# A change to a kernel

A Trainium2 kernel in raw Bass. Each change is traced through the code before it is run; then its result is given, and at the end why.

## The inputs

The reference program's inputs, by name, type and shape:

~~~text
L0_attn_u: float32 [8, 512, 512]
L0_attn_in_proj_w: float32 [2368, 512]
L0_attn_conv_w: float32 [1280, 4]
L0_attn_conv_b: float32 [1280]
L0_attn_dt_bias: float32 [64]
L0_attn_A_log: float32 [64]
L0_attn_D: float32 [64]
L0_attn_norm_weight: float32 [1024]
L0_attn_out_proj_w: float32 [512, 1024]
L0_ffn_gate_up_packed: int32 [2816, 64]
L0_ffn_gate_up_scales: float16 [4, 2816]
L0_ffn_down_packed: int32 [512, 176]
L0_ffn_down_scales: float16 [11, 512]
~~~

## The kernel

This version passes the check below. Parts that the changes do not touch are left out, as marked.

~~~python
from contextlib import ExitStack
import numpy as np
import concourse.bass as bass
from concourse import mybir
ALU = mybir.AluOpType
ACT = mybir.ActivationFunctionType
AX = mybir.AxisListType
F32 = mybir.dt.float32
F16 = mybir.dt.float16
BF16 = mybir.dt.bfloat16
I32 = mybir.dt.int32
U16 = mybir.dt.uint16
RMAX = bass.bass_isa.ReduceOp.max
P = 128
NB = 8
L = 512
DM = 512
KT = DM // P
DI = 1024
CT = DI // P
NH = 64
HD = DI // NH
NS = 128
NP = NH // 2
CH = 64
NC = L // CH
NG = 4
LH = L // 2
SLOTS = NC * NG
TT = L // P
TAPS = 4
IN_COLS = NH + 2 * NS + 2 * DI
# ... lines 33 to 38 stand in the diff
W_BLOCKS = [(0, NH + 2 * NS)] + [(NH + 2 * NS + i * 4 * P, 4 * P) for i in range(2 * DI // (4 * P))]
W_NEEDED = {"dt": 1, "x0": 2, "x4": 3, "z0": 4, "z4": 5}
DT_STEPS = 25
# ... lines 42 to 56 left out
IN_COL = {"dt": 0, "B": NH, "C": NH + NS}
IN_COL |= {f"x{i}": NH + 2 * NS + i * P for i in range(CT)}
IN_COL |= {f"z{i}": NH + 2 * NS + DI + i * P for i in range(CT)}
def need(eng, sem, value):
    if isinstance(value, int) and value <= 0:
        return
    eng.wait_ge(sem, value)
def banks_of(uses):
    return [i % 2 for i in range(len(uses))]
class Stage:
    def __init__(self, kind, b):
        self.kind = kind
        self.scan = b if kind != "pro" else None
        self.proj = {"pro": 0, "body": b + 1, "last": None}[kind]
        uses = {"pro": PRO_USES, "body": BODY_USES, "last": LAST_USES}
        uses = {k: u + [(SLOTS, name) for name in TAIL[k] if name[0] not in "ae" and name != "q3"] for k, u in uses.items()}
        self.uses, self.tail = uses[kind], TAIL[kind]
        pro, body = [[banks_of(uses[k]).count(i) for i in range(2)] for k in ("pro", "body")]
        self.base = [0, 0] if kind == "pro" else [b * body[i] + pro[i] for i in range(2)]
    def bank(self, name):
        at = [u for _, u in self.uses].index(name)
# ... lines 78 to 83 left out
        return Stage("pro", 0) if isinstance(self.scan, int) and self.scan == 0 else Stage("body", self.scan - 1)
    def last_z(self):
# ... lines 86 to 91 stand in the diff
    def step(self, ins, then=None):
        self.k += 1
        ins.then_inc(self.sem, 1)
        self.eng.wait_ge(self.sem, self.base + self.k)
        if then:
            then(self.eng)
    def end(self):
        assert self.k == self.per, (self.k, self.per)
def build(nc, u_t, u_tok, w_in_t, conv_w, conv_b, dt_bias, a_log, d_skip, norm_w, w_out_t,
          gu_words, gu_scales, dn_words, dn_scales, all_scales, c_sel, c_rhs, c_lhs, c_dec, c_ident, c_mask,
          c_shift, out, nb=NB):
    ctx = ExitStack()
    with ctx:
        def sem(name):
            return ctx.enter_context(nc.semaphore(name))
        cs_dram = nc.dram_tensor("cs_dram", [nb, 3 * NH, L], BF16, kind="Internal")
# ... lines 108 to 123 left out
        up_factor, dn_in_scale, down_undo = scal[:, 2:3], scal[:, 3:4], scal[:, 6:7]
# ... lines 125 to 191 left out
        fw_hi = sb("fw_hi", [P, 2, DEC], F16)
        fw_lo = sb("fw_lo", [P, 2, DEC], F16)
        p1.close()
        rooms = [(xs, k * XB_COLS) for k in range(KT - 1)] + [(pre, (CT - 1) * L)]
        w_xb, w_z = [[t[:, :, :].rearrange("p a b -> p (a b)")[:, at:at + n] for t, at in places]
                     for n, places in ((XB_COLS, rooms), (DI, [(zg, k * DI) for k in range(KT)]))]
        assert (KT - 1) * XB_COLS <= CT * L and XB_COLS <= 3 * L
        def w_src(k, col, n):
            return w_xb[k][:, col:col + n] if col < XB_COLS else w_z[k][:, col - XB_COLS:col - XB_COLS + n]
        p2 = ExitStack()
        def sb2(name, shape, dt=F32):
            return p2.enter_context(nc.sbuf_tensor(name, shape, dt))
        gu_w = sb2("gu_w", [P, KT, 2 * FI], F16)
# ... lines 205 to 220 stand in the diff
        junk = sb2("junk", [P, DM])
        ss2 = sb2("ss2", [P, 2])
        ms2 = sb2("ms2", [P, 2])
        ri2 = sb2("ri2", [P, 2])
        rk2 = sb2("rk2", [P, 2])
# ... lines 226 to 232 stand in the diff
        ps_d = [bank("ps_d0"), bank("ps_d1")]
        ps_t, ps_s, ps_yd, ps_yo = bank("ps_t"), bank("ps_s"), bank("ps_yd"), bank("ps_yo")
# ... lines 235 to 252 left out
        x1_out = [sem("x1_out0"), sem("x1_out1")]
# ... lines 254 to 300 left out
        xh_done = sem("xh_done")
        xl_done = sem("xl_done")
        gs_in = sem("gs_in")
        gs_done = sem("gs_done")
        gu_full = sem("gu_full")
        act_read = sem("act_read")
        dve_read = sem("dve_read")
        part_done = sem("part_done")
        sg_done = sem("sg_done")
        hf_done = sem("hf_done")
        hh_done = sem("hh_done")
        hl_done = sem("hl_done")
        dn_full = sem("dn_full")
        ss_done = sem("ss_done")
        ms_done = sem("ms_done")
        ri_done = sem("ri_done")
        o_chain = sem("o_chain")
        rs_done = sem("rs_done")
        o_done = sem("o_done")
        out_out = [sem("out_out0"), sem("out_out1")]
        W_STEPS = KT + 2
        N_GW = 16 * (W_STEPS + 3)
# ... lines 323 to 329 stand in the diff
        SLICE_G, SLICE_D = 2 * FI // NB, DM // NB
        assert SLICE_G == DEC and FT * SLICE_D == 2 * DEC
        fw_units = [("g", i) for i in range(KT)] + [("d", i) for i in range(2)]
        DECODE_AT = {"body": {21: [(0, 0), (0, 1)], 25: [(0, 2), (0, 3)], 27: [(1, 0), (1, 1)], 29: [(1, 2), (1, 3)]},
# ... lines 334 to 340 stand in the diff
        @block.sync
        def _(sp):
            def load_u(b, wait):
                if wait:
                    need(sp, u_hi_done, b * KT)
                    settled(sp)
                    need(sp, u_lo_done, b * KT)
                    settled(sp)
                    need(sp, u_max, b)
                    settled(sp)
                sp.dma_start(u32[:, :, :], u_t.rearrange("(k p) t -> p k t", p=P)[:, :, bass.ds(b * L, L)])\
                  .then_inc(u_in, 16)
            def store_parts(b):
                sp.wait_ge(dt_dve, (b + 1) * DT_STEPS)
                settled(sp)
# ... lines 356 to 403 left out
            def load_res(b, tt):
                need(sp, x1_out[tt % 2], b * 32 + 16 * (tt // 2))
                settled(sp)
                sp.dma_start(res[:, tt % 2, :], u_tok[bass.ds(b * L + tt * P, P), :]).then_inc(res_in[tt % 2], 16)
            def store_x1(b, tt):
                sp.wait_ge(x1_done, b * TT + tt + 1)
                settled(sp)
                sp.dma_start(x1_dram[bass.ds(b * L + tt * P, P), :], res[:, tt % 2, :]).then_inc(x1_out[tt % 2], 16)
            def load_fw(b, k):
# ... lines 413 to 422 left out
                for dst, src in loads:
                    sp.dma_start(dst, src).then_inc(fw_in[k % 2], 16)
            def store_fw(b, k):
# ... lines 426 to 428 left out
                if kind == "g":
                    sp.dma_start(gu_dram[i][:, bass.ds(b * SLICE_G, DEC)], fw_hi[:, k % 2, :]).then_inc(fw_out[k % 2], 16)
# ... lines 431 to 451 left out
            def load_weights(step):
                if step < KT:
                    cols = slice(0, SLICE_G * (nb - 1))
                    sp.dma_start(gu_w[:, step, cols], gu_dram[step][:, cols]).then_inc(gw_in, 16)
                else:
                    part, cols = step - KT, slice(0, SLICE_D * (nb - 1))
                    sp.dma_start((dn_hi, dn_lo)[part][:, :, cols], dn_dram[part][:, :, cols]).then_inc(gw_in, 16)
            def load_last_slices():
                cols = slice(SLICE_G * (nb - 1), SLICE_G * nb)
                sp.dma_start(gu_w[:, :, cols], gu_dram.rearrange("k p n -> p k n")[:, :, cols]).then_inc(gw_in, 16)
                cols = slice(SLICE_D * (nb - 1), SLICE_D * nb)
                for part in range(2):
                    sp.dma_start((dn_hi, dn_lo)[part][:, :, cols], dn_dram[part][:, :, cols]).then_inc(gw_in, 16)
            def load_xa(f):
                need(sp, tr_full, f * KT)
                settled(sp)
                sp.dma_start(xa[:, :, :], x1_dram[bass.ds(f * L, L), :].rearrange("(t p) n -> p t n", p=P)).then_inc(xa_in, 16)
            def ahead(st, n):
# ... lines 470 to 476 left out
                if n == 2 + W_STEPS:
                    for k in range(2):
                        sp.wait_ge(x1_out[k], 32)
# ... lines 480 to 528 left out
            for dst, src in small:
                sp.dma_start(dst, src).then_inc(small_in, 16)
            for k in range(KT):
                sp.dma_start(w_z[k], w_in_t[k * P:(k + 1) * P, XB_COLS:IN_COLS]).then_inc(w_z_in[k], 16)
            for dst, src in later:
                if src.dtype == U16:
                    src = src.bitcast(BF16)
                sp.dma_start(dst, src).then_inc(const_in, 16)
# ... lines 537 to 542 left out
            with sp.Fori(1, nb - 1) as i:
                body(Stage("body", i))
            body(Stage("last", nb - 1))
            for k in range(2):
                sp.wait_ge(x1_out[k], nb * 32)
            def load_xr(f, tt):
# ... lines 549 to 569 stand in the diff
        def _(pe):
            mm, tr = nc.tensor.matmul, nc.tensor.transpose
            def project(st, name):
# ... lines 573 to 580 left out
                col, m = IN_COL[name], (NH if name == "dt" else P)
                passes = [(w_hi, u_hi), (w_hi, u_lo), (w_lo, u_hi)]
                for k in range(KT):
                    for j, (w, u) in enumerate(passes):
# ... lines 585 to 587 left out
            def square_sum(st, tt):
                pe.wait_ge(sum_chain, (st.scan * NC + 2 * tt + 2) * 3)
                if tt == TT - 1:
                    pe.wait_ge(y1_done, (st.scan + 1) * 7)
                    mm(ps_yo[:, 0:1], ssum[:, tt * P:(tt + 1) * P], ones[:, :], start=True, stop=True).then_inc(q3_full, 1)
# ... lines 593 to 664 left out
            def turn(f, tiles):
                pe.wait_ge(xa_in, 16 * (f + 1))
                for i in tiles:
                    need(pe, xl_done, f * KT + i - 1)
                    for t in range(TT):
                        last = tr(ps_t2[i % 2][:, t * P:(t + 1) * P], xa[:, t, i * P:(i + 1) * P], ident[:, :])
                    last.then_inc(tr_full, 1)
# ... lines 672 to 688 left out
            def tail(st):
                if st.kind == "last":
                    pe.wait_ge(e_done, nb * SLOTS)
                    turn(0, range(KT))
                for name in st.tail:
                    if name[0] == "a":
                        aux(st.proj, 0, int(name[1]))
                    elif name[0] == "e":
# ... lines 697 to 703 left out
            pe.wait_ge(w_out_done, 1)
            body(Stage("body", 0))
# ... lines 706 to 749 stand in the diff
            for name in ("o2", "o3"):
                bk, _, full = end.bank(name)
                pe.wait_ge(in_free[bk], full)
# ... lines 753 to 762 stand in the diff
            def split_hi(b, before, tiles):
                act.wait_ge(u_scale, (b + 1) * 5)
# ... lines 765 to 767 left out
                for k in tiles:
                    ac(u_hi[:, k, :], u32[:, k, :], ACT.Identity, scale=uscale[:, 0:1]).then_inc(u_hi_done, 1)
            def take_dt(st):
# ... lines 771 to 773 left out
                for h in range(2):
                    last = ac(dta[h * NH:(h + 1) * NH, :], ps_in[bk][0:NH, h * LH:(h + 1) * LH], ACT.Identity,
                              bias=dtbias[:, 0:1], scale=uundo[0:NH, 0:1])
                last.then_inc(in_free[bk], 1)
            def exp_dt(b):
                act.wait_ge(dt_dve, b * DT_STEPS + 1)
                ac(dtb[:, :], dtb[:, :], ACT.Exp).then_inc(dt_act, 1)
            def exp_cs(b):
                act.wait_ge(dt_dve, b * DT_STEPS + 17)
                need(act, e_out, b * E_OUT)
                ac(ecs[:, :], dte[:, :], ACT.Exp).then_inc(ecs_done, 1)
                ac(ends[:, :], dte[:, CH - 1:LH:CH], ACT.Exp).then_inc(ends_done, 1)
            def ln_dt(b):
                act.wait_ge(dt_dve, b * DT_STEPS + 15)
                ac(dtc[:, :], dta[:, :], ACT.Ln).then_inc(dt_act, 1)
# ... lines 789 to 795 left out
            def silu_all(st):
# ... lines 797 to 802 left out
                ac(bc[:, :, :], pre[:, 0:2, :], ACT.Silu).then_inc(silu_done, 1)
                for h in range(2):
                    ac(xs[:, 4 * h:4 * h + 4, :], pre[:, 2 + 4 * h:6 + 4 * h, :], ACT.Silu).then_inc(silu_done, 1)
            def take_z(st, name):
# ... lines 807 to 814 left out
                ac(zg[:, int(name[1]), :], ps_in[bk][:, :], ACT.Silu, scale=uundo[:, 0:1]).then_inc(in_free[bk], 1)
# ... lines 816 to 838 left out
            def square(b, c):
                act.wait_ge(gate_done, b * NC + c + 1)
                need(act, sum_chain, (b * NC + c) * 3)
                ac(sq[:, :, :], zg[:, :, c * CH:(c + 1) * CH], ACT.Square).then_inc(sq_done, 1)
            def exp_group(b, n):
# ... lines 844 to 846 left out
                ac(decay[:, n % NG, :, :].rearrange("p a b -> p (a b)"), ps_d[n % 2][:, :], ACT.Exp).then_inc(e_done, 1)
            def body(st):
                b = st.scan
                for n in range(SLOTS):
# ... lines 851 to 861 left out
                        exp_dt(st.proj)
                    if st.proj is not None and n == 20:
# ... lines 864 to 879 stand in the diff
                    order.remove("z3")
                    order.insert(order.index("z4"), "z3")
                for name in order:
# ... lines 883 to 887 left out
                    elif name[0] == "a":
                        aux(st.proj, 0, int(name[1]))
                    elif name[0] == "e":
                        exp_group(st.proj, int(name[1]))
                    elif name[0] == "z":
                        take_z(st, name)
            def weights_hi(block):
                col, n = W_BLOCKS[block]
                for k in range(KT):
                    ac(w_hi[:, k, col:col + n], w_src(k, col, n), ACT.Identity, scale=w_in_scale).then_inc(w_hi_done, 1)
            act.wait_ge(small_in, N_SMALL)
            ac(aneg[:, :], aneg[:, :], ACT.Exp).then_inc(pro_act, 1)
# ... lines 900 to 921 left out
            tail(pro)
            body(Stage("body", 0))
# ... lines 924 to 977 stand in the diff
            def measure_u(b):
                dve.wait_ge(u_in, (b + 1) * 16)
                need(dve, u_all, b)
                v.tensor_reduce(umax[:, :], u32[:, :, :], AX.XY, ALU.max, apply_absolute_value=True).then_inc(u_max, 1)
            def scale_u(b, before):
                ch = Chain(dve, u_scale, 5, b)
# ... lines 984 to 995 left out
            def split_lo(b, tiles):
                for k in tiles:
                    dve.wait_ge(u_hi_done, b * KT + k + 1)
                    v.scalar_tensor_tensor(u_lo[:, k, :], u32[:, k, :], uscale[:, 0:1], u_hi[:, k, :],
                                           ALU.mult, ALU.subtract).then_inc(u_lo_done, 1)
# ... lines 1001 to 1056 left out
            def decode(b, k, part):
# ... lines 1058 to 1075 left out
                elif kind == "d":
                    need(dve, fw_out[k % 2], b * FW_DMA + 16 * (k // 2))
                    ch.step(v.tensor_copy(fw_hi[:, k % 2, :], fw_w[:, :]))
                    v.tensor_tensor(fw_lo[:, k % 2, :], fw_w[:, :], fw_hi[:, k % 2, :], ALU.subtract).then_inc(fw_done, 1)
# ... lines 1080 to 1087 left out
            def add_state(b, c, h2):
                def part(ap):
# ... lines 1090 to 1092 left out
                if c == 0:
                    need(dve, yo_full, b * 7)
                    v.tensor_copy(part(state[:, :]), new).then_inc(s_add, 1)
                else:
                    dve.wait_ge(sd_done, b * 6 + c)
                    dve.wait_ge(yo_full, b * 7 + c)
                    v.tensor_tensor(part(state[:, :]), new, part(state_d[:, :]), ALU.add).then_inc(s_add, 1)
            def flat(ap):
                return ap.rearrange("p a b -> p (a b)")
            def y_before(b, c):
                if c > 0:
# ... lines 1104 to 1110 left out
                    v.tensor_tensor(y[:, c % 2, :, :], y[:, c % 2, :, :], yoff[:, :, :], ALU.add).then_inc(y2_done, 1)
            def y_all(b, c):
# ... lines 1113 to 1115 left out
                v.tensor_tensor(flat(y[:, c % 2, :, :]), ps_yd[:, :], flat(y[:, c % 2, :, :]), ALU.add).then_inc(y_done, 1)
            def mean_square(st, tt):
# ... lines 1118 to 1124 left out
                v.tensor_scalar(msv[:, tt:tt + 1], src[:, 0:1], 1.0 / DI, 1e-5, ALU.mult, ALU.add).then_inc(free, 1)
            def norm_tile(st, tt):
# ... lines 1127 to 1134 left out
                v.scalar_tensor_tensor(res[:, i, :], ps_in[bk][:, :], rinv[:, tt:tt + 1], res[:, i, :],
                                       ALU.mult, ALU.add).then_inc(in_free[bk], 1)
                dve.wait_ge(in_free[bk], full)
                ch.step(v.bn_stats(bn[:, i, :], res[:, i, :]), settled)
                ch.step(v.bn_aggr(mv[:, i, :], bn[:, i, :]))
                v.tensor_scalar(mv[:, i, 1:2], mv[:, i, 1:2], 1e-5, None, ALU.add).then_inc(ln_chain, 1)
            def norm_tile_end(st, tt):
                b, i = st.scan, tt % 2
                dve.wait_ge(rstd_done, b * TT + tt + 1)
                v.tensor_scalar(res[:, i, :], res[:, i, :], mv[:, i, 0:1], rstd[:, i:i + 1],
                                ALU.subtract, ALU.mult).then_inc(x1_done, 1)
            def use_in(st, slot):
                for name in st.at(slot):
                    if name in CONV_TILES:
                        taps(st, name)
                    elif name[0] == "q":
                        mean_square(st, int(name[1]))
                    elif name[0] == "o":
# ... lines 1153 to 1162 stand in the diff
                mixing(b, 0)
                mixing(b, 1)
                for n in range(SLOTS):
# ... lines 1166 to 1191 left out
                    for k, part in DECODE_AT[st.kind].get(n, []):
                        decode(b, k, part)
                y_all(b, NC - 1)
                norm_tile_end(st, TT - 2)
# ... lines 1196 to 1202 stand in the diff
                                    ALU.mult, ALU.mult).then_inc(gs_done, 1)
                use_in(st, SLOTS)
# ... lines 1205 to 1207 left out
                for k in DECODE_LATE[st.kind]:
                    for part in range(4):
                        decode(b, k, part)
            ch = Chain(dve, pro_dve, W_SCALED, 0)
# ... lines 1212 to 1240 left out
            def weights_lo(block):
                col, n = W_BLOCKS[block]
                for k in range(KT):
                    dve.wait_ge(w_hi_done, KT * block + k + 1)
                    v.scalar_tensor_tensor(w_lo[:, k, col:col + n], w_src(k, col, n), w_in_scale,
                                           w_hi[:, k, col:col + n], ALU.mult, ALU.subtract).then_inc(w_lo_done, 1)
# ... lines 1247 to 1270 left out
            last.then_inc(w_out_done, 1)
            body(Stage("body", 0))
# ... lines 1273 to 1308 stand in the diff
                v.tensor_scalar(ms2[:, i:i + 1], ss2[:, i:i + 1], 1.0 / DM, 1e-6, ALU.mult, ALU.add).then_inc(ms_done, 1)
            def residual(f, tt):
                i = tt % 2
                ch = Chain(dve, o_chain, 20, f)
                ch.k = 5 * tt
                dve.wait_ge(ri_done, f * TT + tt + 1)
                ch.step(v.tensor_scalar(rk2[:, i:i + 1], ri2[:, i:i + 1], down_undo, None, ALU.mult))
# ... lines 1316 to 1321 stand in the diff
            def normed(f, tt):
                i = tt % 2
# ... lines 1324 to 1347 stand in the diff
            def reduce_u(b):
                pool.wait_ge(u_max, b + 1)
                need(pool, u_scale, b * 5)
                settled(pool)
                g_.partition_all_reduce(umax_all[:, :], umax[:, :], P, RMAX).then_inc(u_all, 1)
            def to_end(b, n):
# ... lines 1354 to 1358 left out
                pairs = slice(g * CT, (g + 1) * CT)
                g_.tensor_tensor(xend[:, pairs, :], xpad[:, c % 2, pairs, :],
# ... lines 1361 to 1373 left out
            def gate(st, c):
# ... lines 1375 to 1379 left out
                g_.tensor_tensor(zg[:, :, t], y[:, c % 2, :, :], zg[:, :, t], ALU.mult).then_inc(gate_done, 1)
# ... lines 1381 to 1388 left out
            def root(st, tt):
# ... lines 1390 to 1394 left out
                g_.tensor_tensor(rinv[:, tt:tt + 1], msv[:, tt:tt + 1], half[:, :], ALU.pow).then_inc(rinv_done, 1)
            def ln_root(b, tt):
                pool.wait_ge(ln_chain, b * 12 + 3 * tt + 3)
                g_.tensor_tensor(rstd[:, tt % 2:tt % 2 + 1], mv[:, tt % 2, 1:2], half[:, :], ALU.pow).then_inc(rstd_done, 1)
            def body(st):
# ... lines 1400 to 1420 left out
                gate(st, NC - 1)
# ... lines 1422 to 1426 left out
            g_.memset(xpad[:, :, :, :], 0.0).then_inc(pro_pool, 1)
            reduce_u(0)
            pool.wait_ge(pro_dve, MAXES_READY)
            g_.partition_all_reduce(maxes_all[:, :], maxes[:, :], P, RMAX).then_inc(pro_pool, 1)
            reduce_u(1)
            body(Stage("body", 0))
# ... lines 1433 to 1454 stand in the diff
                g_.tensor_tensor(ri2[:, i:i + 1], ms2[:, i:i + 1], half[:, :], ALU.pow).then_inc(ri_done, 1)
            def root_of_var(f, tt):
# ... lines 1457 to 1473 stand in the diff
    import concourse.bacc as bacc
    from concourse.bass_utils import run_bass_kernel_spmd
# ... lines 1476 to 1481 left out
    args.append(nc.dram_tensor("out", [NB * L, DM], F32, kind="ExternalOutput").ap())
    build(nc, *args)
    result = run_bass_kernel_spmd(nc, [arrays], core_ids=[0])
    return result.results[0]["out"].reshape(NB, L, DM)
def lay_out(u, w_in, conv_w, conv_b, dt_bias, a_log, d, norm_w, w_out, gu, gu_s, dn, dn_s):
# ... lines 1487 to 1491 left out
    zs, xb, ds = w_in[:DI], w_in[DI:2 * DI + 2 * NS], w_in[2 * DI + 2 * NS:]
# ... lines 1493 to 1536 left out
~~~

## The check

Each version is built for the chip and then run in the instruction-level simulator with its race detector on. The run must end, and the outputs must be finite and agree with the reference within bounds. A version can fail by a data race, a semaphore race, a deadlock, NaN or inf, wrong values, a read of memory that it has not written, or a refusal by the build. The simulator fills memory that was never written with NaN and refuses most reads of bytes that still belong to an earlier tile.

## Change 1, to the kernel above

~~~diff
--- before.py
+++ after.py
@@ -33,6 +33,10 @@
 FI = 1408
 FT = FI // P
 GU_SCALES = KT * 2 * FI // P
+GU_ORDER = [("g", 0), ("g", 2), ("u", 0), ("u", 2), ("g", 1), ("g", 3), ("u", 1), ("u", 3)]
+UE = len(GU_ORDER)
+UNITS = FT * UE
+TILE_UNITS = UNITS // TT
 ALL_SCALES = GU_SCALES + FT * DM // P
 MAXES_READY, W_SCALED = 2, 6
 XB_COLS = NH + 2 * NS + DI
@@ -86,6 +90,34 @@
         found = [self.bank(f"z{i}") for i in (CT - 2, CT - 1)]
         assert found[0][0] != found[1][0]
         return [(bk, full) for bk, _, full in found]
+class Period:
+    def __init__(self, f, par, at):
+        self.f, self.d, self.par = f, f - 1, par
+        self.gate, self.down, self.older, self.next = at < NB, 1 <= at <= NB, at >= 2, at + 1 < NB
+        self.first = at == 0
+    def tiles(self, u, lag):
+        at = u - lag
+        if self.older and at == 0:
+            return [(self.d - 1, TT - 1)]
+        if self.down and at > 0 and at % TILE_UNITS == 0:
+            return [(self.d, at // TILE_UNITS - 1)]
+        return []
+    def index(self, m):
+        return self.f * FT + m
+    def buf(self, m):
+        return (self.par + m) % 2
+    def hidden(self, m):
+        if m == 0:
+            return (1 - self.par, FT - 1) if self.down else None
+        return (self.par, m - 1) if self.gate else None
+def periods(eng, run):
+    for at in range(2):
+        run(Period(at, at, at))
+    with eng.Fori(1, NB // 2 - 1) as i:
+        for par in range(2):
+            run(Period(2 * i + par, par, 2 + par))
+    for at in range(NB - 2, NB + 2):
+        run(Period(at, at % 2, at))
 class Chain:
     def __init__(self, eng, sem, per, b):
         self.eng, self.sem, self.per, self.base, self.k = eng, sem, per, b * per, 0
@@ -205,16 +237,16 @@
         dn_hi = sb2("dn_hi", [P, FT, DM], F16)
         dn_lo = sb2("dn_lo", [P, FT, DM], F16)
         xa = sb2("xa", [P, TT, DM])
-        xt_hi = sb2("xt_hi", [P, KT, L], F16)
-        xt_lo = sb2("xt_lo", [P, KT, L], F16)
+        xt_hi0 = sb2("xt_hi0", [P, KT, L], F16)
+        xt_lo0 = sb2("xt_lo0", [P, KT, L], F16)
         gs16 = sb2("gs16", [P, KT, 2 * FT], F16)
         gs = sb2("gs", [P, KT, 2 * FT])
         gate_sum = sb2("gate_sum", [P, 2, L])
         up_sum = sb2("up_sum", [P, 2, L])
         gate_part = sb2("gate_part", [P, 2, L])
         up_part = sb2("up_part", [P, 2, L])
-        h_hi = sb2("h_hi", [P, FT, L], F16)
-        h_lo = sb2("h_lo", [P, FT, L], F16)
+        h_hi0 = sb2("h_hi0", [P, FT, L], F16)
+        h_lo0 = sb2("h_lo0", [P, FT, L], F16)
         sg = sb2("sg", [P, 2, L])
         hf = sb2("hf", [P, 2, L])
         xr = sb2("xr", [P, 2, DM])
@@ -226,7 +258,12 @@
         bn2 = sb2("bn2", [P, 2, 6])
         mv2 = sb2("mv2", [P, 2, 2])
         rs2 = sb2("rs2", [P, 2])
+        xt_hi1 = sb2("xt_hi1", [P, KT, L], F16)
+        xt_lo1 = sb2("xt_lo1", [P, KT, L], F16)
+        h_hi1 = sb2("h_hi1", [P, FT, L], F16)
+        h_lo1 = sb2("h_lo1", [P, FT, L], F16)
         p2.close()
+        xt_hi, xt_lo, h_hi, h_lo = (xt_hi0, xt_hi1), (xt_lo0, xt_lo1), (h_hi0, h_hi1), (h_lo0, h_lo1)
         def bank(name):
             return ctx.enter_context(nc.psum_tensor(name, [P, 512], F32))
         ps_in = [bank("ps_in0"), bank("ps_in1")]
@@ -323,7 +360,9 @@
         FW_DMA, FW_STEPS = 16 * 4, 4 * KT + 6 * 2
         def fw_dmas(k):
             return 16 * (k // 2 + 1) + 16 * (k >= KT)
-        GU_ORDER = [("g", 0), ("g", 1), ("u", 0), ("u", 1), ("g", 2), ("u", 2), ("g", 3), ("u", 3)]
+        TURN_AT = [12 + TILE_UNITS * i for i in range(KT)]
+        TILE_MMS = 3 * FT
+        assert UNITS % TT == 0 and 2 * TILE_MMS == 3 * TILE_UNITS
         N_SMALL, N_CONST = 16 * 5, 16 * 17
         PARTS_OUT = 16 * 18
         E_OUT, EBC_IN = 16 * 8, 16 * 8
@@ -334,7 +373,7 @@
                      "last": {n: [(n // 4, n % 4)] for n in range(24)}}
         DECODE_LATE = {"body": [2, 3, 4, 5], "last": []}
         ps_t2, ps_n = ps_d, [ps_yd, ps_yo]
-        ps_gu = [ps_yd] + ps_d + ps_in + [ps_t, ps_s, ps_yo]
+        ps_gu = ps_in + [ps_t, ps_s]
         block = ctx.enter_context(nc.Block())
         def settled(eng):
             eng.sem_inc(passed, 1)
@@ -549,21 +588,25 @@
                 need(sp, out_out[tt % 2], f * 32 + 16 * (tt // 2))
                 settled(sp)
                 sp.dma_start(xr[:, tt % 2, :], x1_dram[bass.ds(f * L + tt * P, P), :]).then_inc(xr_in[tt % 2], 16)
-            def ffn(f, last):
-                load_xr(f, 0)
-                load_xr(f, 1)
-                if not last:
-                    load_xa(f + 1)
-                for tt in range(TT):
-                    sp.wait_ge(o_done, f * TT + tt + 1)
-                    settled(sp)
-                    sp.dma_start(out[bass.ds(f * L + tt * P, P), :], xr[:, tt % 2, :]).then_inc(out_out[tt % 2], 16)
-                    if tt < 2:
-                        load_xr(f, tt + 2)
-            ffn(0, False)
-            with sp.Fori(1, nb - 1) as f:
-                ffn(f, False)
-            ffn(nb - 1, True)
+            def store_out(f, tt):
+                sp.wait_ge(o_done, f * TT + tt + 1)
+                settled(sp)
+                sp.dma_start(out[bass.ds(f * L + tt * P, P), :], xr[:, tt % 2, :]).then_inc(out_out[tt % 2], 16)
+            def ffn(p):
+                if p.next:
+                    load_xa(p.f + 1)
+                if p.down:
+                    load_xr(p.d, 0)
+                if p.older:
+                    store_out(p.d - 1, TT - 1)
+                if p.down:
+                    load_xr(p.d, 1)
+                if p.down:
+                    for tt in range(TT - 1):
+                        store_out(p.d, tt)
+                        if tt < TT - 2:
+                            load_xr(p.d, tt + 2)
+            periods(sp, ffn)
             for k in range(2):
                 sp.wait_ge(out_out[k], nb * 32)
         @block.tensor
@@ -706,44 +749,41 @@
             with pe.Fori(1, nb - 1) as i:
                 body(Stage("body", i))
             body(Stage("last", nb - 1))
-            def gate_up(f):
-                pe.wait_ge(xh_done, (f + 1) * KT)
-                pe.wait_ge(xl_done, (f + 1) * KT)
-                for m in range(FT):
-                    for e, (which, g) in enumerate(GU_ORDER):
-                        need(pe, act_read if e < 4 else dve_read, (f * FT + m - 1) * 4 + e % 4 + 1)
-                        if m == 0 and e in (0, 7):
-                            need(pe, o_chain, (f * TT - (2 if e == 0 else 1)) * 5 + 2)
-                        col = (FI if which == "u" else 0) + m * P
-                        for j, x in enumerate((xt_hi, xt_lo)):
-                            last = mm(ps_gu[e][:, :], gu_w[:, g, col:col + P], x[:, g, :], start=(j == 0), stop=(j == 1))
-                        last.then_inc(gu_full, 1)
-            def turn_next(f, last, tiles):
-                if not last:
-                    pe.wait_ge(act_read, (f + 1) * FT * 4 - 1)
-                    turn(f + 1, tiles)
-            def down(f, final):
-                for tt in range(TT):
-                    if tt == 1:
-                        turn_next(f, final, (2, 3))
-                    if tt == 0:
-                        pe.wait_ge(act_read, (f + 1) * FT * 4 - 3)
-                    if tt == 1:
-                        pe.wait_ge(dve_read, (f + 1) * FT * 4)
-                    need(pe, o_chain, (f * TT + tt - 1) * 5 - 3)
-                    t = slice(tt * P, (tt + 1) * P)
-                    for k in range(FT):
-                        if tt == 0:
-                            pe.wait_ge(hh_done, f * FT + k + 1)
-                            pe.wait_ge(hl_done, f * FT + k + 1)
-                        for j, (h, w) in enumerate(((h_hi, dn_hi), (h_hi, dn_lo), (h_lo, dn_hi))):
-                            last = mm(ps_n[tt % 2][:, :], h[:, k, t], w[:, k, :],
-                                      start=(k == 0 and j == 0), stop=(k == FT - 1 and j == 2))
+            def gate_up(p, u):
+                m, e = divmod(u, UE)
+                which, g = GU_ORDER[e]
+                need(pe, dve_read if e % 2 else act_read, p.f * (UNITS // 2) + (u - len(ps_gu)) // 2 + 1)
+                col = (FI if which == "u" else 0) + m * P
+                for j, x in enumerate((xt_hi, xt_lo)):
+                    last = mm(ps_gu[u % len(ps_gu)][:, :], gu_w[:, g, col:col + P], x[p.par][:, g, :],
+                              start=(j == 0), stop=(j == 1))
+                last.then_inc(gu_full, 1)
+            def down(p, at):
+                d, par = p.d, 1 - p.par
+                tt, step = divmod(at, TILE_MMS)
+                k, j = divmod(step, 3)
+                if step == 0:
+                    need(pe, o_chain, (d * TT + tt - 2) * 5 + 2)
+                if tt == 0 and j == 0:
+                    pe.wait_ge(hh_done, d * FT + k + 1)
+                    pe.wait_ge(hl_done, d * FT + k + 1)
+                h, w = ((h_hi, dn_hi), (h_hi, dn_lo), (h_lo, dn_hi))[j]
+                last = mm(ps_n[tt % 2][:, :], h[par][:, k, tt * P:(tt + 1) * P], w[:, k, :],
+                          start=(step == 0), stop=(step == TILE_MMS - 1))
+                if step == TILE_MMS - 1:
                     last.then_inc(dn_full, 1)
-            def ffn(f, last):
-                gate_up(f)
-                turn_next(f, last, (0, 1))
-                down(f, last)
+            def ffn(p):
+                if p.gate:
+                    pe.wait_ge(xh_done, (p.f + 1) * KT)
+                    pe.wait_ge(xl_done, (p.f + 1) * KT)
+                for u in range(UNITS):
+                    if p.gate:
+                        gate_up(p, u)
+                    if p.down:
+                        for at in range(3 * u // 2, 3 * (u + 1) // 2):
+                            down(p, at)
+                    if p.next and u in TURN_AT:
+                        turn(p.f + 1, [TURN_AT.index(u)])
             end = Stage("last", nb - 1)
             pe.wait_ge(t_free, nb * NC * NA)
             pe.wait_ge(s_add, nb * 14)
@@ -753,10 +793,7 @@
             pe.wait_ge(y_done, nb * NC)
             pe.wait_ge(q3_free, nb)
             pe.wait_ge(gw_in, N_GW)
-            ffn(0, False)
-            with pe.Fori(1, nb - 1) as f:
-                ffn(f, False)
-            ffn(nb - 1, True)
+            periods(pe, ffn)
         @block.scalar
         def _(act):
             ac = nc.scalar.activation
@@ -864,16 +901,16 @@
                         exp_cs(st.proj)
                         ln_dt(st.proj)
                 tail(st)
-            def turn(f, tiles):
+            def turn(f, par, tiles):
                 for i in tiles:
                     act.wait_ge(tr_full, f * KT + i + 1)
                     if i == 0:
-                        need(act, gu_full, f * FT * 8)
-                    ac(xt_hi[:, i, :], ps_t2[i % 2][:, :], ACT.Copy, scale=1024.0).then_inc(xh_done, 1)
+                        need(act, gu_full, (f - 1) * UNITS)
+                    ac(xt_hi[par][:, i, :], ps_t2[i % 2][:, :], ACT.Copy, scale=1024.0).then_inc(xh_done, 1)
             def tail(st):
                 if st.kind == "last":
                     act.wait_ge(dt_dve, nb * DT_STEPS)
-                    turn(0, range(KT))
+                    turn(0, 0, range(KT))
                     square(st.scan, NC - 1)
                 order = list(st.tail)
                 if "z3" in order:
@@ -924,54 +961,61 @@
             with act.Fori(1, nb - 1) as i:
                 body(Stage("body", i))
             body(Stage("last", nb - 1))
-            def read(f, m, e, dst):
+            def read(p, u):
+                m, e = divmod(u, UE)
                 which, g = GU_ORDER[e]
-                act.wait_ge(gu_full, (f * FT + m) * 8 + e + 1)
+                at, i = p.index(m), p.buf(m)
+                act.wait_ge(gu_full, p.f * UNITS + u + 1)
+                if e == 0:
+                    dst = gate_sum
+                    need(act, sg_done, at - 1)
+                elif e == 2:
+                    dst = up_sum
+                    need(act, hf_done, at - 1)
+                elif e == 4:
+                    dst = gate_part
+                    need(act, part_done, (at - 2) * 2 + 1)
+                else:
+                    dst = up_part
+                    need(act, part_done, (at - 1) * 2)
                 ch = (FT if which == "u" else 0) + m
-                ac(dst[:, m % 2, :], ps_gu[e][:, :], ACT.Identity, scale=gs[:, g, ch:ch + 1]).then_inc(act_read, 1)
-            def hidden(f, first):
-                for m in range(FT + 2):
-                    at = f * FT + m
-                    if m < FT:
-                        need(act, sg_done, at - 1)
-                        read(f, m, 0, gate_sum)
-                        need(act, part_done, (at - 2) * 2 + 1)
-                        read(f, m, 1, gate_part)
-                        need(act, hf_done, at - 1)
-                        read(f, m, 2, up_sum)
-                        need(act, part_done, (at - 1) * 2)
-                        read(f, m, 3, up_part)
-                    if m == 1 and first:
-                        for k in range(2):
-                            act.wait_ge(x1_out[k], nb * 32)
-                    if 1 <= m <= FT:
-                        act.wait_ge(dve_read, (at - 1) * 4 + 3)
-                        need(act, hf_done, at - 2)
-                        ac(sg[:, (m - 1) % 2, :], gate_sum[:, (m - 1) % 2, :], ACT.Silu).then_inc(sg_done, 1)
-                    if m >= 2:
-                        act.wait_ge(hf_done, at - 1)
-                        if m == 2:
-                            need(act, dn_full, f * TT)
-                        ac(h_hi[:, m - 2, :], hf[:, (m - 2) % 2, :], ACT.Copy).then_inc(hh_done, 1)
-            def squares(f, last):
-                for tt in range(TT):
-                    if tt == 1 and not last:
-                        turn(f + 1, (2, 3))
-                    act.wait_ge(dn_full, f * TT + tt + 1)
-                    need(act, ms_done, f * TT + tt - 1)
-                    need(act, ss_done, f * TT + tt)
-                    ac(junk[:, :], ps_n[tt % 2][:, :], ACT.Square, scale=down_undo,
-                       accum_out=ss2[:, tt % 2:tt % 2 + 1]).then_inc(ss_done, 1)
-            def ffn(f, first, last):
-                hidden(f, first)
-                if not last:
-                    turn(f + 1, (0, 1))
-                squares(f, last)
+                ac(dst[:, i, :], ps_gu[u % len(ps_gu)][:, :], ACT.Identity, scale=gs[:, g, ch:ch + 1]).then_inc(act_read, 1)
+            def silu(p, m):
+                at, i = p.index(m) - 1, p.buf(m - 1)
+                act.wait_ge(part_done, at * 2 + 1)
+                need(act, hf_done, at - 1)
+                ac(sg[:, i, :], gate_sum[:, i, :], ACT.Silu).then_inc(sg_done, 1)
+            def hidden_hi(p, m):
+                at, i = p.index(m) - 1, p.buf(m - 1)
+                par, k = p.hidden(m)
+                act.wait_ge(hf_done, at + 1)
+                if m == 1:
+                    need(act, dn_full, (p.f - 1) * TT)
+                ac(h_hi[par][:, k, :], hf[:, i, :], ACT.Copy).then_inc(hh_done, 1)
+            def squares(d, tt):
+                act.wait_ge(dn_full, d * TT + tt + 1)
+                need(act, ms_done, d * TT + tt - 1)
+                need(act, ss_done, d * TT + tt)
+                ac(junk[:, :], ps_n[tt % 2][:, :], ACT.Square, scale=down_undo,
+                   accum_out=ss2[:, tt % 2:tt % 2 + 1]).then_inc(ss_done, 1)
+            def ffn(p):
+                for u in range(UNITS):
+                    m, e = divmod(u, UE)
+                    if p.gate and e % 2 == 0:
+                        read(p, u)
+                    if e == 2 and p.hidden(m):
+                        if p.first and m == 1:
+                            for k in range(2):
+                                act.wait_ge(x1_out[k], nb * 32)
+                        silu(p, m)
+                    if e == 6 and p.hidden(m):
+                        hidden_hi(p, m)
+                    for d, tt in p.tiles(u, 0):
+                        squares(d, tt)
+                    if p.next and u - 2 in TURN_AT:
+                        turn(p.f + 1, 1 - p.par, [TURN_AT.index(u - 2)])
             act.wait_ge(gs_done, 1)
-            ffn(0, True, False)
-            with act.Fori(1, nb - 1) as f:
-                ffn(f, False, False)
-            ffn(nb - 1, False, True)
+            periods(act, ffn)
         @block.vector
         def _(dve):
             v = nc.vector
@@ -1153,10 +1197,10 @@
                         if int(name[1]) == TT - 1:
                             mean_square(st, TT - 1)
                         norm_tile(st, int(name[1]))
-            def turn(f, tiles):
+            def turn(f, par, tiles):
                 for i in tiles:
                     dve.wait_ge(xh_done, f * KT + i + 1)
-                    v.scalar_tensor_tensor(xt_lo[:, i, :], ps_t2[i % 2][:, :], 1024.0, xt_hi[:, i, :],
+                    v.scalar_tensor_tensor(xt_lo[par][:, i, :], ps_t2[i % 2][:, :], 1024.0, xt_hi[par][:, i, :],
                                            ALU.mult, ALU.subtract).then_inc(xl_done, 1)
             def body(st):
                 b = st.scan
@@ -1196,7 +1240,7 @@
                 use_in(st, SLOTS - 1)
                 if st.kind == "last":
                     dve.wait_ge(parts_out, nb * PARTS_OUT)
-                    turn(0, range(KT))
+                    turn(0, 0, range(KT))
                     dve.wait_ge(gs_in, 16)
                     v.tensor_scalar(gs[:, :, 0:FT], gs16[:, :, 0:FT], 2.0 ** -10, None, ALU.mult)
                     v.tensor_scalar(gs[:, :, FT:2 * FT], gs16[:, :, FT:2 * FT], up_factor, inv2[:, 1:2],
@@ -1273,36 +1317,22 @@
             with dve.Fori(1, nb - 1) as i:
                 body(Stage("body", i))
             body(Stage("last", nb - 1))
-            def read(f, m, e):
+            def read(p, u):
+                m, e = divmod(u, UE)
                 which, g = GU_ORDER[e]
-                at = f * FT + m
-                dve.wait_ge(gu_full, at * 8 + e + 1)
-                if g == 2:
-                    dve.wait_ge(part_done, at * 2 + 1 + (which == "u"))
-                else:
-                    dve.wait_ge(dve_read, at * 4 + e - 5)
-                acc = (up_sum if which == "u" else gate_sum)[:, m % 2, :]
+                dve.wait_ge(gu_full, p.f * UNITS + u + 1)
+                dve.wait_ge(act_read, p.f * (UNITS // 2) + u // 2 + 1)
+                acc = {1: gate_sum, 3: up_sum, 5: gate_part, 7: up_part}[e][:, p.buf(m), :]
                 ch = (FT if which == "u" else 0) + m
-                v.scalar_tensor_tensor(acc, ps_gu[e][:, :], gs[:, g, ch:ch + 1], acc, ALU.mult, ALU.add)\
+                v.scalar_tensor_tensor(acc, ps_gu[u % len(ps_gu)][:, :], gs[:, g, ch:ch + 1], acc, ALU.mult, ALU.add)\
                     .then_inc(dve_read, 1)
-            def hidden(f, first):
-                for m in range(FT + 1):
-                    if m < FT:
-                        read(f, m, 4)
-                        read(f, m, 5)
-                    if m == 1 and not first:
-                        normed(f - 1, TT - 1)
-                    if m >= 1:
-                        at = f * FT + m - 1
-                        dve.wait_ge(dve_read, at * 4 + 4)
-                        dve.wait_ge(sg_done, at + 1)
-                        need(dve, hh_done, at - 1)
-                        need(dve, hl_done, at - 1)
-                        v.tensor_tensor(hf[:, (m - 1) % 2, :], up_sum[:, (m - 1) % 2, :], sg[:, (m - 1) % 2, :],
-                                        ALU.mult).then_inc(hf_done, 1)
-                    if m < FT:
-                        read(f, m, 6)
-                        read(f, m, 7)
+            def hidden(p, m):
+                at, i = p.index(m) - 1, p.buf(m - 1)
+                dve.wait_ge(sg_done, at + 1)
+                dve.wait_ge(part_done, at * 2 + 2)
+                need(dve, hh_done, at - 1)
+                need(dve, hl_done, at - 1)
+                v.tensor_tensor(hf[:, i, :], up_sum[:, i, :], sg[:, i, :], ALU.mult).then_inc(hf_done, 1)
             def mean_square2(f, tt):
                 i = tt % 2
                 dve.wait_ge(ss_done, f * TT + tt + 1)
@@ -1316,6 +1346,10 @@
                 dve.wait_ge(xr_in[i], f * 32 + 16 * (tt // 2) + 16)
                 ch.step(v.scalar_tensor_tensor(xr[:, i, :], ps_n[i][:, :], rk2[:, i:i + 1], xr[:, i, :],
                                                ALU.mult, ALU.add))
+            def spread(f, tt):
+                i = tt % 2
+                ch = Chain(dve, o_chain, 20, f)
+                ch.k = 5 * tt + 2
                 ch.step(v.bn_stats(bn2[:, i, :], xr[:, i, :]), settled)
                 ch.step(v.bn_aggr(mv2[:, i, :], bn2[:, i, :]))
                 v.tensor_scalar(mv2[:, i, 1:2], mv2[:, i, 1:2], 1e-5, None, ALU.add).then_inc(o_chain, 1)
@@ -1324,24 +1358,24 @@
                 dve.wait_ge(rs_done, f * TT + tt + 1)
                 v.tensor_scalar(xr[:, i, :], xr[:, i, :], mv2[:, i, 0:1], rs2[:, i:i + 1],
                                 ALU.subtract, ALU.mult).then_inc(o_done, 1)
-            def norms(f, last):
-                for tt in range(TT):
-                    if tt == 1 and not last:
-                        turn(f + 1, (2, 3))
-                    mean_square2(f, tt)
-                    residual(f, tt)
-                    if tt < TT - 1:
-                        normed(f, tt)
-            def ffn(f, first, last):
-                hidden(f, first)
-                if not last:
-                    turn(f + 1, (0, 1))
-                norms(f, last)
-            ffn(0, True, False)
-            with dve.Fori(1, nb - 1) as f:
-                ffn(f, False, False)
-            ffn(nb - 1, False, True)
-            normed(nb - 1, TT - 1)
+            def ffn(p):
+                for u in range(UNITS):
+                    m, e = divmod(u, UE)
+                    if p.gate and e % 2 == 1:
+                        read(p, u)
+                    if e == 5 and p.hidden(m):
+                        hidden(p, m)
+                    for d, tt in p.tiles(u, 3):
+                        mean_square2(d, tt)
+                    for d, tt in p.tiles(u, 7):
+                        residual(d, tt)
+                    for d, tt in p.tiles(u, 9):
+                        spread(d, tt)
+                    for d, tt in p.tiles(u, 13):
+                        normed(d, tt)
+                    if p.next and u - 5 in TURN_AT:
+                        turn(p.f + 1, 1 - p.par, [TURN_AT.index(u - 5)])
+            periods(dve, ffn)
         @block.gpsimd
         def _(pool):
             g_ = nc.gpsimd
@@ -1433,22 +1467,17 @@
             with pool.Fori(1, nb - 1) as i:
                 body(Stage("body", i))
             body(Stage("last", nb - 1))
-            def hidden(f, first):
-                for m in range(FT + 2):
-                    at = f * FT + m
-                    if m < FT:
-                        for i, (to, part) in enumerate(((gate_sum, gate_part), (up_sum, up_part))):
-                            pool.wait_ge(act_read, at * 4 + 2 * i + 2)
-                            g_.tensor_tensor(to[:, m % 2, :], to[:, m % 2, :], part[:, m % 2, :], ALU.add)\
-                                .then_inc(part_done, 1)
-                    if m == 0 and not first:
-                        root_of_var(f - 1, TT - 1)
-                    if m >= 2:
-                        pool.wait_ge(hh_done, at - 1)
-                        if m == 2:
-                            need(pool, dn_full, f * TT)
-                        g_.tensor_tensor(h_lo[:, m - 2, :], hf[:, (m - 2) % 2, :], h_hi[:, m - 2, :], ALU.subtract)\
-                            .then_inc(hl_done, 1)
+            def add_part(p, m, to, part, i):
+                at, buf = p.index(m), p.buf(m)
+                pool.wait_ge(dve_read, at * 4 + 3 + i)
+                g_.tensor_tensor(to[:, buf, :], to[:, buf, :], part[:, buf, :], ALU.add).then_inc(part_done, 1)
+            def hidden_lo(p, m):
+                at, i = p.index(m) - 1, p.buf(m - 1)
+                par, k = p.hidden(m)
+                pool.wait_ge(hh_done, at + 1)
+                if m == 1:
+                    need(pool, dn_full, (p.f - 1) * TT)
+                g_.tensor_tensor(h_lo[par][:, k, :], hf[:, i, :], h_hi[par][:, k, :], ALU.subtract).then_inc(hl_done, 1)
             def root_of_y(f, tt):
                 i = tt % 2
                 pool.wait_ge(ms_done, f * TT + tt + 1)
@@ -1457,17 +1486,20 @@
                 i = tt % 2
                 pool.wait_ge(o_chain, f * 20 + 5 * tt + 5)
                 g_.tensor_tensor(rs2[:, i:i + 1], mv2[:, i, 1:2], half[:, :], ALU.pow).then_inc(rs_done, 1)
-            def ffn(f, first):
-                hidden(f, first)
-                for tt in range(TT):
-                    root_of_y(f, tt)
-                    if tt < TT - 1:
-                        root_of_var(f, tt)
-            ffn(0, True)
-            with pool.Fori(1, nb - 1) as f:
-                ffn(f, False)
-            ffn(nb - 1, False)
-            root_of_var(nb - 1, TT - 1)
+            def ffn(p):
+                for u in range(UNITS):
+                    m, e = divmod(u, UE)
+                    for d, tt in p.tiles(u, 3):
+                        root_of_y(d, tt)
+                    for d, tt in p.tiles(u, 11):
+                        root_of_var(d, tt)
+                    if p.gate and e == 5:
+                        add_part(p, m, gate_sum, gate_part, 0)
+                    if p.gate and e == 7:
+                        add_part(p, m, up_sum, up_part, 1)
+                    if e == 7 and p.hidden(m):
+                        hidden_lo(p, m)
+            periods(pool, ffn)
 def kernel(L0_attn_u, L0_attn_in_proj_w, L0_attn_conv_w, L0_attn_conv_b, L0_attn_dt_bias, L0_attn_A_log,
            L0_attn_D, L0_attn_norm_weight, L0_attn_out_proj_w, L0_ffn_gate_up_packed, L0_ffn_gate_up_scales,
            L0_ffn_down_packed, L0_ffn_down_scales):
~~~

### Trace

1. Hunks in order.
- Constants: GU_ORDER pairs g0/g2 and g1/g3. UE=8, UNITS=88, TILE_UNITS=22.
- `Period` and `periods`: indices f, d=f-1, parity, tile schedule.
- SBUF: second copies xt_hi1, xt_lo1, h_hi1, h_lo1 after `rs2`.
- TURN_AT=[12,34,56,78], TILE_MMS=33, ps_gu cut to ps_in0, ps_in1, ps_t, ps_s.
- SP: xa, xr and out DMAs reordered (xa_in, xr_in, out_out, o_done).
- PE: gate_up, down and turn interleaved (gu_full, dn_full, tr_full).
- ACT: even e reads, silu, h_hi, squares, turn.
- DVE: odd e reads, hf, mean square, residual, spread, normed, turn.
- Pool: part sums, h_lo, roots.

2. Period coverage. The prologue runs f=0,1. `eng.Fori(1, NB // 2 - 1)` gives i=1,2, so f=2,3,4,5. The end runs at=6..9. At 8, gate is false and d=7. At 9 only `older` is true, with d-1=7. Tile lists: at u-lag=22,44,66 tiles 0,1,2 of d; tile 3 comes at 0 of the next period. Periods 1..9 thus give all 32 tiles once. `2 * i + par` puts the integer on the left of the loop value; no printed line shows that form failing.

3. Space. The new buffers take 2*4096 + 2*11264 = 30720 bytes per partition. The visible p2 buffers were about 115 KB, so p2 becomes about 146 KB. The persistent part is in left-out lines, so the total cannot be formed; against the about 208 KiB that the Trainium skill's SBUF page gives as usable there is much room for it. Older p2 names keep their offsets because the new ones stand last.

4. Who still uses the bytes under the new buffers? The first writer is ACT at period 0, u=14, into xt_hi1. At u=10 ACT has already waited `x1_out[k], nb * 32` and, in silu, `part_done` 1, so Pool is past phase one. gu_full places PE past its `gw_in` wait. DVE writes xt_lo1 only after xh_done. h_hi1 and h_lo1 come in period 1. Closed by the u=10 waits for what is printed.

5. Gate/up banks. Unit u uses bank u%4, even for ACT, odd for DVE. PE waits for `p.f * 44 + (u - 4)//2 + 1`. u=4 in f=0: act_read 1, the read of u=0. u=0 in f=2: 87, the 43rd even read of f=1, u=84, the same bank. u=3 in f=2: dve_read 88, the read of u=87. Negative or zero integers are skipped by `need`; those banks were drained by the phase-one waits on in_free, t_free and s_add. Each bank has one reader, so no ACT/DVE pair meets.

6. Sums. e0/e1 build gate_sum (groups 0,2), e2/e3 up_sum, e4/e5 gate_part (1,3), e6/e7 up_part. DVE waits act_read u//2+1: u=1 needs the first, u=7 the fourth. Pool waits dve_read at*4+3 for gate (e1,e5 done) and +4 for up. Both results are complete, and `part_done` counts two per m. Does the reordered GU_ORDER break a scale? Both matmul and scale index the same g; that settles it.

7. Double buffers of the sums. For index at, ACT rewrites gate_sum after sg_done at-1 (silu of at-2), up_sum after hf_done at-1, gate_part after part_done 2(at-2)+1, up_part after 2(at-1). All name the former user of that half. `buf` is (par+m)%2, and f*11+m has that parity, also across m=0.

8. Hidden values. Silu waits part_done 2at+1 and hf_done at-1. DVE hf waits sg_done at+1, part_done 2at+2, hh/hl at-1. ACT h_hi waits hf_done at+1, and Pool h_lo waits hh_done at+1. At m=0 `hidden` returns (1-par, 10), the last k of d. Reuse of h[par] by f waits at m=1 on dn_full (f-1)*4, which is all of down(f-2). For f=2 that is 4, finished in period 1. Safe.

9. Down. The ranges 3u//2 to 3(u+1)//2 cover 0..131; tile 0 ends at u=21, tile 3 at u=87. k=10 of tile 0 is at step 30, u=20; its h comes from ACT u=6 and Pool u=7. PE only needs reads through u=16 for gate unit 20, so no cycle. Bank tt%2 waits `(d*TT+tt-2)*5+2`, the residual two tiles back. That residual followed ri_done, hence ms_done, hence ss_done, so ACT had finished with the bank too. Gate pairs, the down group and transposes use disjoint banks; PSUM `start` clears only its own 2 KiB bank, as the Trainium skill's PSUM page states, so the open down group keeps its bits.

10. Transposes. PE tile i waits xl_done f'*4+i-1, which frees ps_d[i%2]. ACT i=0 waits gu_full (f'-1)*88: the xt copy being overwritten was last read in period f'-2. DVE reads the bank only after xh_done. SP reloads xa for f+1 after tr_full (f+1)*4, all transposes of f. Positions 12, 14, 17 and the last 78, 80, 83 lie inside the period.

11. Norm pipeline deadlock test. Middle tile at 44: ACT squares u=44, DVE mean u=47, Pool root u=47, DVE residual u=51, spread u=53, Pool u=55, normed u=57. Pool at 47 runs the root before add_part and needs DVE's u=47 work, which needs Pool's earlier part at most. At u=53 DVE hidden(6) needs Pool's e7 at u=47, already earlier. Tile at 66: 69, 73, 75, 77, 79, the same. Tile 3 at 0: 3, 7, 9, 11, 13. No cycle appears.

12. The split Chain. residual uses 5tt+1 and +2; `spread` starts with `ch.k = 5 * tt + 2` and makes +3, +4, +5. Only DVE increments o_chain, and the first two are waited inside `step`, so xr is complete before bn_stats. root_of_var waits +5, normed waits rs_done. The count per d is 20, as `Chain(dve, o_chain, 20, f)` expects.

13. SP. Is xr[1] loaded over an unsent tile? load_xr(d,1) stands after store_out(d-1,3) and waits out_out[1] d*32, which includes it. load_xr(d,0) waits d*32 on out_out[0] for (d-1,2). Loads 2 and 3 wait for stores 0 and 1. Load_xa(f+2) follows store_out of tile 2 (DVE u=79) and is needed by PE only at u=12 of period f+1. No two DMAs on one semaphore overlap in a way a wait could mix.

14. gs. DVE reads gs at its u=1 without its own gs_done wait. It first waits act_read 1, and ACT had waited `gs_done, 1` before any read, so the writes have landed.

15. The ends. Period 8 has no reads, yet silu, hf, h_hi and h_lo for m=0 run on index 87 from part sums 175 and 176 of period 7. Period 9 finishes tile (7,3), and SP's final out_out wait of nb*32 matches 16 stores per semaphore.

16. Weighing. No ordering fault or wait cycle was found in the printed lines. The riskiest new access is ACT's write of xt_hi1 over phase-one bytes at u=14, closed by the `x1_out` wait at u=10 together with part_done. What remains is the unseen SBUF total and the loop-value arithmetic in the doubled loop body. The forecast is that the version passes.

Verdict before the run: it passes the check (chance of passing: 82 in 100).

### Result

The version passed the check. It also gave the right result on a Trainium2 chip.

## Why change 1 passed

A near version deadlocked:

~~~text
DeadlockException: Deadlock detected!
simulate(): machine quiescent with 6 timeline(s) still parked — deadlock:
  Core 0: SP waits for DVE, DVE waits for PE, PE waits for SP.
  The program has branches, so an instruction said to be still to come may never run.
  Core 0: SP is stuck at I-1120 (EventSemaphore, just before kernel.py:594): o_done (Sem196) is 3 and must be >= 4. DVE I-12924 (TensorScalarPtr, kernel.py:1359) would add 1, but comes 6 instructions after I-12909, where DVE is stuck; 20 more instructions would add to it.
[cut]
~~~

From that version to this one:

~~~diff
--- before.py
+++ after.py
@@ -594,4 +594,6 @@
                 sp.dma_start(out[bass.ds(f * L + tt * P, P), :], xr[:, tt % 2, :]).then_inc(out_out[tt % 2], 16)
             def ffn(p):
+                if p.next:
+                    load_xa(p.f + 1)
                 if p.down:
                     load_xr(p.d, 0)
@@ -600,6 +602,4 @@
                 if p.down:
                     load_xr(p.d, 1)
-                if p.next:
-                    load_xa(p.f + 1)
                 if p.down:
                     for tt in range(TT - 1):
~~~

The fragile place is SP's order in period 2, the first where `older` is true. There `store_out(0, 3)` waits `o_done` 4, which only `normed(0, 3)` gives, at DVE u=13 and after DVE's `read` of u=13. That read needs PE's unit 13. PE first runs `turn(3, [0])` after unit 12, and it waits `xa_in` 64, that is, for `load_xa(3)`.

This version puts `load_xa(p.f + 1)` at the head of SP's `ffn`. Its only own wait, `tr_full` 12 in period 2, is met by transposes of period 1, and the SP item before it needs `o_done` 3, also from period 1. So the load is issued before SP parks.

The near version issued it after `store_out(p.d - 1, TT - 1)` and `load_xr(p.d, 1)`. Its message fits: `o_done` is 3 and must be 4, and SP waits for DVE, DVE for PE, PE for SP. The DVE instruction stuck, I-12909, is likely the read of u=13; the excerpt does not name its wait. The rule comes from code and message: SP runs its waits in program order, so a DMA behind a parked wait is never issued. The pass in the simulator and the separate chip run each cover this version; the near version on a chip is not run.

The trace in hindsight. Step 13 decided it: "Load_xa(f+2) follows store_out of tile 2 (DVE u=79) and is needed by PE only at u=12". Recounted, 66 + 13 = 79 and `TURN_AT[0]` is 12; both hold. It did not say what would follow if the load stood behind tile 3's store at DVE u=13. Step 11 tested cycles between DVE, ACT and Pool without SP, and step 16 named the `xt_hi1` write as riskiest instead. Step 3's "much room for it" was a guess over left-out allocations, and step 2 left the form `2 * i + par` open; the pass settles both.

To carry over. When a kernel is software-pipelined across iterations, check for each load on a DMA-issuing queue whether a store wait ahead of it needs work that comes after that load's consumer in the same period.
